# A change to a kernel

A Trainium2 kernel in raw Bass. Each change is traced through the code before it is run; then its result is given, and at the end why.

## The inputs

The reference program's inputs, by name, type and shape:

~~~text
x: float32 [8, 2048, 128]
adj: float32 [8, 2048, 2048]
L0_gnn_W: float32 [128, 128]
L0_gnn_b: float32 [128]
L1_gnn_WQ: float32 [128, 128]
L1_gnn_WK: float32 [128, 128]
L1_gnn_p: float32 [128]
L2_gnn_weight: float32 [128, 128]
L2_gnn_bias: float32 [128]
L3_gnn_W: float32 [128, 128]
L3_gnn_b: float32 [128]
~~~

## The kernel

This version passes the check below. Parts that the changes do not touch are left out, as marked.

~~~python
import concourse.bass as bass
from concourse import mybir
from contextlib import ExitStack
import numpy as np
F32 = mybir.dt.float32
F16 = mybir.dt.float16
BF16 = mybir.dt.bfloat16
I32 = mybir.dt.int32
ALU = mybir.AluOpType
ACT = mybir.ActivationFunctionType
AX = mybir.AxisListType
P = 128
BANK = 512
QUAD = 32
# ... lines 15 to 19 left out
NORM_BOUND = 1.01 * P
def halves(words):
    return words.bitcast(F16).rearrange("p (n e) -> p n e", e=2)
def build(nc, x, adj, w0, b0, wq, wk, p, w2, b2, w3, b3, out):
    B, N, D = x.shape
    T = N // P
    CHUNKS = N // BANK
    PER = BANK // P
    STEPS = T // PER
    GROUPS = QUAD
    assert D == P and T % 2 == 0 and B > 2
    N_ACT = 12
    KIND = ["D"] * GROUPS
    for a in range(N_ACT):
        KIND[(a * GROUPS + GROUPS - 2) // N_ACT] = "A"
    N_OF = {k: KIND.count(k) for k in "AD"}
    RANK = [KIND[:g].count(KIND[g]) for g in range(GROUPS)]
    assert N_OF["A"] == N_ACT
    RING = 2
    assert N_OF["A"] % RING == 0 and N_OF["D"] % RING == 0
    HALF = N // 2
    HALF_TILES = T // 2
    UNITS = 2 * T
    PIECES = 4
    RAWS = 4
    AHEAD = 1
    PLACES = T * GROUPS
# ... lines 47 to 60 stand in the diff
    q_kept = nc.dram_tensor("q_kept", (B, P, N), F32, kind="Internal").ap()
    q_pair_kept = nc.dram_tensor("q_pair_kept", (B, P, N), F32, kind="Internal").ap()
    k_kept = nc.dram_tensor("k_kept", (B * T, P, P), F32, kind="Internal").ap()
    k_pair_kept = nc.dram_tensor("k_pair_kept", (B * T, P, P), F32, kind="Internal").ap()
    with ExitStack() as ctx:
        def sb(name, shape, dt=F32):
            return ctx.enter_context(nc.sbuf_tensor(name, shape, dt))
        def sem(name):
            return ctx.enter_context(nc.semaphore(name))
        big = sb("big", [P, 8 * RING, N])
        ring = {"D": big[:, 0:4 * RING, :], "A": big[:, 4 * RING:8 * RING, :]}
        q_bufs = [sb(f"q_f32_{i}", [P, N]) for i in range(2)]
        pair_bufs = [sb(f"q_pair_{i}", [P, N]) for i in range(2)]
        k_cols = sb("k_cols", [P, 2, P])
        k_pair_cols = sb("k_pair_cols", [P, 2, P])
        att = sb("att", [P, N])
# ... lines 77 to 83 left out
        w_sb = {n: sb("w_" + n, [P, P]) for n in ("layer0", "q", "k", "layer2", "layer3")}
        bias = {n: sb("bias_" + n, [P, P]) for n in ("layer0", "layer2", "layer3")}
# ... lines 86 to 116 left out
        diag_fix = sb("diag_fix", [P, 2, T])
        diag_more = diag_fix[:, 0, :]
        deg_sum = sb("deg_sum", [P, 3, T])
        dis_new = sb("dis_new", [P, 3, T])
        dis_hold = sb("dis_hold", [P, 2, T])
        dis_use = sb("dis_use", [P, 2, T])
        dis = {"layer0": dis_new[:, 0, :], "layer2": dis_use[:, 0, :], "layer3": dis_use[:, 1, :]}
        stats = sb("stats", [P, PER, 6])
        moments = sb("moments", [P, PER, 2])
        var_eps = sb("var_eps", [P, PER])
        rstd = sb("rstd", [P, PER])
        first = sb("first", [P, 10])
        plus_half, ones, norm2, bound2 = first[:, 0:1], first[:, 1:3], first[:, 3:5], first[:, 5:6]
        bound, bound_p, unit, unit_inv = first[:, 6:7], first[:, 7:8], first[:, 8:9], first[:, 9:10]
        scale_up = sb("scale_up", [P, 1])
        bank_max = sb("bank_max", [P, CHUNKS])
        neg_max = sb("neg_max", [P, 1])
        row_sum = sb("row_sum", [P, 1])
        row_inv = sb("row_inv", [P, 1])
        att_pre = sb("att_pre", [P, 2, D])
        att_stats = sb("att_stats", [P, 6])
        att_mom = sb("att_mom", [P, 2])
        att_var = sb("att_var", [P, 1])
        att_rstd = sb("att_rstd", [P, 1])
        score = ctx.enter_context(nc.psum_tensor("score", [P, CHUNKS, BANK], F32))
        turn = [ctx.enter_context(nc.psum_tensor(f"turn{i}", [P, BANK], F32)) for i in range(2)]
        acc = [ctx.enter_context(nc.psum_tensor(f"acc{i}", [P, BANK], F32)) for i in range(2)]
        w0_loaded = sem("w0_loaded")
        weights_loaded = sem("weights_loaded")
        ident_cleared = sem("ident_cleared")
        ident_ready = sem("ident_ready")
        windows_cleared = sem("windows_cleared")
        minus_half_ready = sem("minus_half_ready")
        p_split = sem("p_split")
        unit_step = sem("unit_step")
# ... lines 152 to 163 left out
        turn_full = [sem(f"turn{k}_full") for k in range(2)]
        turn_free = [sem(f"turn{k}_free") for k in range(2)]
# ... lines 166 to 195 left out
        rows_used = {"D": sem("vector_rows_used"), "A": sem("scalar_rows_used")}
        scores_read = sem("scores_read")
        mask_loaded = sem("mask_loaded")
        mask_ready = sem("mask_ready")
        bank_scored = sem("bank_scored")
        neg_max_ready = sem("neg_max_ready")
        exp_ready = sem("exp_ready")
        weights_copied = sem("weights_copied")
        acc_full = sem("acc_full")
        acc_free = sem("acc_free")
        row_inv_ready = sem("row_inv_ready")
        att_stats_ready = sem("att_stats_ready")
        att_moments_ready = sem("att_moments_ready")
        att_variance_ready = sem("att_variance_ready")
# ... lines 210 to 215 stand in the diff
        block = ctx.enter_context(nc.Block())
# ... lines 217 to 234 stand in the diff
            return sum(has_sum_row(a, k) for a in range(FIRST, c + 1) for k in range(T) if a < c or k < t)
        LENT_ROWS = [(18, 3), (7, 3)]
# ... lines 237 to 243 stand in the diff
        OPENING, FIRST, LAST, CLOSING = -2, -1, B - 2, B - 1
        def one_of(c, *which):
            return c in which
        def block_of(c, t):
            return c * T + (T + t)
        def layer_of(c, name):
            if one_of(c, OPENING):
                return 0
            if one_of(c, CLOSING):
                return {"layer2": 3 * B - 2, "layer3": 3 * B - 1}[name]
            return c * 3 + {"layer2": 2, "layer3": 3, "layer0": 4}[name]
        def step_of(c, name, s):
            return layer_of(c, name) * STEPS + s
        def piece_of(c, name, s, i, more=0):
            return layer_of(c, name) * (STEPS * T) + (s * T + i + more)
        def side_layers(c):
# ... lines 260 to 266 stand in the diff
            done = [step_of(c, name, s) + 1 for name in side_layers(c) for s in range(STEPS)
                    if start_of(name, s) + TURNED_AT < place]
            return max(done, default=None)
        def qk_at(c, place, what):
            if one_of(c, LAST, CLOSING):
                return []
            return [s for s in range(STEPS) if place == start_of("layer0", s) + QK[what]]
        def slot_place(k):
            return k // len(SLOTS) * GROUPS + SLOTS[k % len(SLOTS)]
        def evict_place(k):
            return k // len(SLOTS) * GROUPS + EVICT[SLOTS[k % len(SLOTS)]]
        def sum_place(u):
            k = 2 * u
            return k // len(SLOTS) * GROUPS + SUM_UNIT[SLOTS[k % len(SLOTS)]]
# ... lines 281 to 284 left out
        def turn_uses(c):
            uses = []
            for place in range(PLACES):
                for k in range(2):
                    uses += [("unit", u, k) for u in units_where(c, lambda u: slot_place(2 * u + k) == place)]
                for what in ("turn", "q", "k"):
# ... lines 291 to 293 left out
        USES = {c: turn_uses(c) for c in (OPENING, FIRST, MIDDLE, LAST, CLOSING)}
        def kind_of(c):
            return c if c in (OPENING, FIRST, LAST, CLOSING) else MIDDLE
        def turn_use(c, use):
# ... lines 298 to 300 left out
            if one_of(c, FIRST):
                return opened + USES[FIRST][use]
            opened += len(USES[FIRST])
            if one_of(c, CLOSING):
                return opened + (B - 2) * len(USES[MIDDLE]) + len(USES[LAST]) + USES[CLOSING][use]
            return c * len(USES[MIDDLE]) + (opened + USES[kind_of(c)][use])
        def weight_use(m, cc):
            return m * CHUNKS + (UNITS + cc)
        def unit_of(b, u):
            return b * UNITS + u
        def gx_loads(c, name):
            if one_of(c, OPENING):
                return 1
            if one_of(c, FIRST):
                return 2
            if one_of(c, CLOSING):
                return 2 * B
            return c * 2 + {"layer2": 3, "layer0": 4}[name]
# ... lines 319 to 333 left out
        def turned_four(k):
            return turn[k][:].rearrange("p (j n) -> p j n", n=P)
        @block.sync
        def _(sp):
            sp.dma_start(w_raw, w0).then_inc(w0_loaded, 16)
            for n, v in (("q", wq), ("k", wk), ("layer2", w2), ("layer3", w3)):
                sp.dma_start(w_sb[n][:], v).then_inc(weights_loaded, 16)
            sp.dma_start(p_col[:], p.rearrange("(d a) -> d a", a=1)).then_inc(weights_loaded, 16)
            for n, v in (("layer0", b0), ("layer2", b2), ("layer3", b3)):
                sp.dma_start(bias[n][:], v.rearrange("(a d) -> a d", a=1).broadcast_to([P, D])) \
# ... lines 344 to 357 left out
            def load_raw(c, u):
                b = c + 2
                if u == 0:
# ... lines 361 to 363 left out
                    if not one_of(c, FIRST):
                        sp.wait_ge(rows_ready["D"], (c + 1) * (T * N_OF["D"]))
                        sp.wait_ge(pool_row_ready, pool_rows(c, 0))
# ... lines 367 to 372 left out
            def load_piece(c, name, s, i):
# ... lines 374 to 376 left out
                b = {"layer2": c, "layer3": c, "layer0": c + 2}[name]
                sp.dma_start(piece[:, i % PIECES, :], adj_turned[b * (STEPS * T) + (s * T + i)]) \
                    .then_inc(piece_loaded[i % PIECES], 16)
            def load_k(c, t):
                sp.wait_ge(k_stored, qk_step(c + 1, t // PER) * 16 + 16)
                sp.wait_ge(pair_stored, split_of(c + 1, t // PER, 1) * 16 + 16)
                n = block_of(c, t)
                if not one_of(c, FIRST) or t > 1:
                    for kind in "AD":
                        sp.wait_ge(rows_ready[kind], (c * T + (T + t - 1)) * N_OF[kind])
                    done = pool_rows(c, t - 1) if t > 0 else pool_rows(c - 1, T - 1)
                    if done > 0:
                        sp.wait_ge(pool_row_ready, done)
# ... lines 390 to 394 left out
            def load_x0(c, s):
                if not one_of(c, OPENING, FIRST):
# ... lines 397 to 411 left out
            def keep_x1(c):
                sp.wait_ge(layer_output, step_of(OPENING, "layer0", STEPS) if one_of(c, FIRST) else
                           c * (3 * STEPS) + 2 * STEPS)
                if not one_of(c, FIRST):
                    sp.wait_ge(acc_free, block_of(c, 0) + AHEAD)
                sp.dma_start(x1[:], gx[:]).then_inc(x1_ready, 16)
            def store_x2(m, t):
                sp.wait_ge(att_output, m + 1 + AHEAD)
                sp.dma_start(x2_kept[m], att_pre[:, t % 2, :]).then_inc(x2_stored[t % 2], 16)
            def store_qk(c, place):
                b = c + 2
                for s in qk_at(c, place, "q_store"):
                    sp.wait_ge(turn_free[1], turn_use(c, ("q", s)) + 1 + AHEAD)
                    sp.dma_start(q_kept[b, :, s * BANK:(s + 1) * BANK], q_new(c)).then_inc(q_stored, 16)
                for s in qk_at(c, place, "k_store"):
# ... lines 427 to 429 left out
                for i, what in enumerate(("q_pair_store", "k_pair_store")):
# ... lines 431 to 439 left out
            def side(c, place):
# ... lines 441 to 447 left out
                for name, s in steps_at(c, place, FIRST_LOAD_AT):
                    if s == 0 and not one_of(c, OPENING):
                        if name == "layer0":
# ... lines 451 to 455 left out
                for at in PIECES_AT:
                    for name, s in steps_at(c, place, at):
                        for i in PIECES_AT[at]:
# ... lines 459 to 461 left out
                for name, s in steps_at(c, place, STORE_AT):
                    if name == "layer3":
                        sp.wait_ge(layer_output, step_of(c, "layer3", s) + 1)
                        sp.dma_start(out[c, s * BANK:(s + 1) * BANK, :].rearrange("(t p) f -> p t f", p=P),
                                     gx[:, s * PER:(s + 1) * PER, :]).then_inc(out_stored, 16)
                if "layer2" in side_layers(c):
                    if place == X1_AT and not one_of(c, CLOSING):
                        keep_x1(c)
                    if place == X2_AT:
                        load_x2(c)
                if "layer0" in side_layers(c):
                    if not one_of(c, OPENING):
                        for s in range(STEPS):
                            if place == start_of("layer3", s) + X0_AT:
# ... lines 476 to 488 left out
            def load_q(c):
                sp.wait_ge(q_stored, qk_step(c + 1, STEPS) * 16)
                sp.wait_ge(piece_used, piece_of(c - 1, "layer0", STEPS - 1, T, AHEAD))
# ... lines 492 to 494 left out
                sp.dma_start(pairs_of(c + 1), q_pair_kept[c + 1]).then_inc(q_pair_loaded, 16)
            def attention(c):
                for place in range(PLACES):
                    t, g = divmod(place, GROUPS)
                    before = not one_of(c, FIRST) or t > 0
                    side(c, place)
                    if g == MASK_LOAD_AT:
                        if before:
                            sp.wait_ge(turn_full[0], weight_use(c * T + (T + t - 1), CHUNKS - 1) + 1)
                        sp.dma_start(att[:], rows[block_of(c, t)]).then_inc(mask_loaded, 16)
                    if g == K_LOAD_AT:
                        if t + 1 < T:
                            load_k(c, t + 1)
# ... lines 508 to 515 stand in the diff
            for s in range(STEPS):
                load_x0(OPENING, s)
            for u in range(UNITS):
                if u + RAWS < UNITS:
                    first_raw_load(u + RAWS)
            for k in range(2):
                sp.wait_ge(turn_free[k], UNITS + AHEAD)
            for m in range(T):
                sp.dma_start(turned_rows[:, m:STEPS * T:T, :], big[:, m, :].rearrange("p (s n) -> p s n", n=BANK)) \
                    .then_inc(first_turned_stored, 16)
            for place in range(PLACES):
                side(OPENING, place)
            keep_x1(FIRST)
            load_k(FIRST, 0)
            load_q(FIRST)
            attention(FIRST)
# ... lines 532 to 538 stand in the diff
        @block.gpsimd
        def _(pool):
            pool.memset(ident[:], 0.0).then_inc(ident_cleared, 1)
            pool.wait_ge(ident_cleared, 1)
            pool.affine_select(out=ident[:], in_=ident[:], compare_op=ALU.not_equal, fill=1.0, base=0,
                               pattern=[[-1, P]], channel_multiplier=1).then_inc(ident_ready, 1)
            pool.wait_ge(minus_half_ready, 1)
            pool.wait_ge(bound_ready, 2)
            pool.tensor_tensor(bound, bound2, plus_half, ALU.pow).then_inc(bound_ready, 1)
            def layer_root(c, name, s):
                n = step_of(c, name, s) + 1
                pool.wait_ge(moments_ready, n)
                pool.tensor_scalar(var_eps[:], moments[:, :, 1], EPS, None, ALU.add).then_inc(variance_ready, 1)
                pool.wait_ge(variance_ready, n)
                pool.tensor_tensor(rstd[:], var_eps[:], minus_half[:, 0:PER], ALU.pow).then_inc(rstd_ready, 1)
            def att_root(m):
                pool.wait_ge(att_moments_ready, m + 1)
# ... lines 556 to 565 stand in the diff
                pool.tensor_scalar(ring["D"][:, RANK[g] % RING * 4 + u, :], pairs_of(c + 1), 3.0e38,
                                   k_pair_cols[:, t % 2, QUAD * u + g:QUAD * u + g + 1], ALU.min, ALU.max) \
                    .then_inc(pool_row_ready, 1)
            def sum_row(c, t):
                g, u = SUM_ROW
                n = block_of(c, t)
                for name, s in sums_at(c, t):
                    pool.wait_ge(sum_begun, step_of(c, name, s) + 1)
                pool.wait_ge(q_pair_loaded, (c + 2) * 16)
                pool.wait_ge(k_loaded[t % 2], (c + 1) * (T // 2 * 32) + (t // 2 * 32 + 32))
                pool.wait_ge(rows_used["D"], n * N_OF["D"] + (RANK[g] + 1))
                pool.tensor_scalar(ring["D"][:, RANK[g] % RING * 4 + u, :], pairs_of(c + 1), 3.0e38,
                                   k_pair_cols[:, t % 2, QUAD * u + g:QUAD * u + g + 1], ALU.min, ALU.max) \
                    .then_inc(pool_sum_row_ready, 1)
# ... lines 580 to 587 left out
                    pool.tensor_tensor(dis_new[:, i, :], deg_sum[:, i, :], minus_half[:], ALU.pow).then_inc(roots_ready, 1)
            def keep_roots(c):
                pool.wait_ge(roots_ready, roots_before(c) + (1 if one_of(c, LAST) else 4))
                pool.tensor_copy(dis_use[:], dis_hold[:]).then_inc(roots_ready, 1)
            def side(c, place):
                for name, s in steps_at(c, place, ROOT_AT):
                    layer_root(c, name, s)
                if place == DIS_AT:
                    if not one_of(c, OPENING, CLOSING):
                        hold_roots(c)
                    if not one_of(c, LAST, CLOSING):
                        degree_roots(c)
                if place == KEEP_AT and not one_of(c, OPENING, CLOSING):
                    keep_roots(c)
# ... lines 602 to 613 stand in the diff
            attention(FIRST)
# ... lines 615 to 621 stand in the diff
        def _(act):
            act.wait_ge(weights_loaded, 16 * 8)
            act.wait_ge(windows_cleared, 2)
            nc.scalar.activation(p_abs[:], p_col[:], ACT.Abs).then_inc(p_split, 1)
            nc.scalar.activation(p_sign[:], p_col[:], ACT.Sign).then_inc(p_split, 1)
            act.wait_ge(w0_turned, 1)
            nc.scalar.activation(w_sb["layer0"][:], score[:, 0, 0:P], ACT.Copy).then_inc(w0_ready, 1)
            act.wait_ge(w0_ready, 1)
            def first_unit(u):
                act.wait_ge(first_raw_loaded[u % RAWS], u // RAWS * 16 + 16)
                if u > 0:
                    act.wait_ge(raw_abs_summed, u)
                nc.scalar.activation(score[:, 0:2, :].rearrange("p c n -> p (c n)"), first_raw(u), ACT.Abs,
                                     accum_out=abs_part[:, u % 2, u // 2:u // 2 + 1]).then_inc(raw_abs_summed, 1)
                act.wait_ge(turn_full[1], u + 1)
                nc.scalar.activation(first_turned(u, 1), turned_four(1), ACT.Copy).then_inc(turn_free[1], 1)
            def copy_unit(c, u, k):
# ... lines 639 to 644 left out
                nc.scalar.activation(stage(c)[:, k * BANK:(k + 1) * BANK], turn[1][:], ACT.Copy).then_inc(turn_free[1], 1)
            def sum_unit(c, u):
# ... lines 647 to 653 left out
                nc.scalar.activation(unread, raw(c), ACT.Copy,
                                     accum_out=deg_part[:, u % 2, u // 2:u // 2 + 1]).then_inc(raw_summed, 1)
                act.wait_ge(raw_summed, unit_of(c + 2, u) + 1)
                nc.scalar.activation(unread, raw(c), ACT.Abs,
                                     accum_out=abs_part[:, u % 2, u // 2:u // 2 + 1]).then_inc(raw_abs_summed, 1)
            def turn_layer(c, name, s):
# ... lines 660 to 662 left out
                summed = units_where(c, lambda u: sum_place(u) < start_of(name, s) + TURNED_AT)
# ... lines 664 to 667 left out
            def queries_keys(c, place):
                b = c + 2
                for s in qk_at(c, place, "copy"):
# ... lines 671 to 673 left out
                    act.wait_ge(turn_full[1], turn_use(c, ("turn", s)) + 1)
                    nc.scalar.activation(x1_turned(c), turn[1][:], ACT.Copy).then_inc(turn_free[1], 1)
                for s in qk_at(c, place, "q_out"):
# ... lines 677 to 679 left out
                    nc.scalar.activation(q_new(c), turn[1][:], ACT.Copy, scale=scale_up[:]).then_inc(turn_free[1], 1)
                for s in qk_at(c, place, "k_out"):
                    act.wait_ge(turn_full[1], turn_use(c, ("k", s)) + 1)
                    nc.scalar.activation(k_new(c), turn[1][:], ACT.Copy, scale=scale_up[:]).then_inc(turn_free[1], 1)
                for i, what in enumerate(("q_high", "k_high")):
                    for s in qk_at(c, place, what):
                        if s + i > 0:
                            act.wait_ge(pair_stored, split_of(b, s, i) * 16)
                        elif not one_of(c, OPENING):
                            act.wait_ge(turned_stored, unit_of(c + 1, UNITS) * 16)
                        act.wait_ge(high_ready, split_of(b, s, i) + 1)
                        nc.scalar.activation(halves(pair_new(c))[:, :, 1], high(c), ACT.Copy, scale=(1.0, -1.0)[i]) \
                            .then_inc(high_written, 1)
            def side(c, place):
                for k in range(2):
                    for u in units_where(c, lambda u: evict_place(2 * u + k) == place):
                        copy_unit(c, u, k)
                for u in units_where(c, lambda u: sum_place(u) == place):
                    sum_unit(c, u)
                for name, s in steps_at(c, place, TURNED_AT):
                    turn_layer(c, name, s)
                queries_keys(c, place)
            def exponentials(n):
                act.wait_ge(neg_max_ready, n)
                nc.scalar.activation(att[:], att[:], ACT.Exp, bias=neg_max[:], accum_out=row_sum[:]).then_inc(exp_ready, 1)
            def copy_weights(m, cc):
                act.wait_ge(turn_full[0], weight_use(m, cc) + 1)
                nc.scalar.activation(att_turned[:, cc % 2, :], turn[0][:], ACT.Copy).then_inc(turn_free[0], 1)
            def attention(c):
                for place in range(PLACES):
                    t, g = divmod(place, GROUPS)
                    before = t > 0 or not one_of(c, FIRST)
                    n = block_of(c, t)
                    if before and g == EXP_AT:
                        exponentials(n)
                    side(c, place)
                    if KIND[g] == "A":
                        if RANK[g] == 0:
                            if t == 0:
                                act.wait_ge(q_loaded, (c + 2) * 16)
                                if one_of(c, FIRST):
                                    act.wait_ge(first_turned_stored, T * 16)
# ... lines 722 to 724 left out
                        for u in range(P // QUAD):
                            if before and u == 1 and g in COPY_IN:
# ... lines 727 to 729 left out
                            ins = nc.scalar.activation(ring["A"][:, RANK[g] % RING * 4 + u, :], q_of(c + 1), ACT.Relu,
                                                       bias=k_cols[:, t % 2, QUAD * u + g:QUAD * u + g + 1])
                        ins.then_inc(rows_ready["A"], 1)
# ... lines 733 to 736 left out
            attention(FIRST)
            for c in range(B - 2):
                attention(c)
            attention(LAST)
            exponentials(B * T)
            for cc in range(CHUNKS):
                copy_weights(B * T - 1, cc)
# ... lines 744 to 746 left out
        def _(dve):
# ... lines 748 to 761 left out
            for i in range(2):
                ins = nc.vector.tensor_scalar(norm2[:, i:i + 1], acc[i][:, 0:1], NORM_BOUND, None, ALU.mult)
            ins.then_inc(bound_ready, 1)
# ... lines 765 to 774 left out
            nc.vector.reciprocal(unit_inv, unit).then_inc(unit_step, 1)
# ... lines 776 to 806 left out
            def scale_nodes(c, name, s):
                if name == "layer3":
                    dve.wait_ge(layer_output, step_of(c, "layer2", s) + 1)
                else:
                    dve.wait_ge(gx_loaded[s], gx_loads(c, name) * 16)
                if name == "layer0":
# ... lines 813 to 817 left out
                if name == "layer2":
# ... lines 819 to 823 left out
            def add_bias(c, name, s):
                dve.wait_ge(gs_ready, layer_of(c, name) * STEPS + STEPS)
                tiles = slice(s * PER, (s + 1) * PER)
                nc.vector.tensor_tensor(gx[:, tiles, :], gx[:, tiles, :],
                                        bias[name][:].rearrange("p (a f) -> p a f", a=1).broadcast_to([P, PER, D]),
                                        ALU.add).then_inc(biased, 1)
            def sum_layer(c, name, s):
# ... lines 831 to 833 left out
                for j in range(PER):
                    t = s * PER + j
                    ins = nc.vector.scalar_tensor_tensor(out=gx[:, t, :], in0=acc[0][:, j * P:(j + 1) * P],
                                                         scalar=dis[name][:, t:t + 1], in1=gx[:, t, :],
                                                         op0=ALU.mult, op1=ALU.add)
                    if j == 0:
                        ins.then_inc(sum_begun, 1)
                ins.then_inc(layer_summed, 1)
                dve.wait_ge(layer_summed, n)
                for j in range(PER):
                    ins = nc.vector.bn_stats(stats[:, j, :], gx[:, s * PER + j, :])
                ins.then_inc(stats_ready, 1)
# ... lines 846 to 848 left out
                for j in range(PER):
                    ins = nc.vector.bn_aggr(moments[:, j, :], stats[:, j, :])
                ins.then_inc(moments_ready, 1)
            def norm_layer(c, name, s):
                dve.wait_ge(rstd_ready, step_of(c, name, s) + 1)
                for j in range(PER):
                    t = s * PER + j
                    ins = nc.vector.tensor_scalar(gx[:, t, :], gx[:, t, :], moments[:, j, 0:1], rstd[:, j:j + 1],
                                                  ALU.subtract, ALU.mult)
                ins.then_inc(layer_output, 1)
# ... lines 859 to 874 left out
            def side(c, place):
                for name in side_layers(c):
                    for s in range(STEPS):
                        if place == start_of(name, 0) + SCALE_AT[name][s]:
                            scale_nodes(c, name, s)
                for name, s in steps_at(c, place, BIAS_AT):
                    add_bias(c, name, s)
                for name, s in steps_at(c, place, SUM_AT):
                    sum_layer(c, name, s)
                for name, s in steps_at(c, place, NORM_OUT_AT):
# ... lines 885 to 887 left out
                for i, what in enumerate(("q_split", "k_split")):
                    for s in qk_at(c, place, what):
                        split(c, s, i)
            def mask(n):
                dve.wait_ge(mask_loaded, n * 16 + 16)
                nc.vector.tensor_scalar(att[:], att[:], 0.0, NEG_INF, ALU.is_le, ALU.mult).then_inc(mask_ready, 1)
            def masked_scores(n):
                dve.wait_ge(mask_ready, n)
                for cc in range(CHUNKS):
                    if cc < CHUNKS - 1:
                        dve.wait_ge(bank_scored, n * (CHUNKS - 1) + (cc + 2 - CHUNKS))
                    else:
                        dve.wait_ge(rows_used[KIND[-1]], scored(n))
                    part = att[:, cc * BANK:(cc + 1) * BANK]
                    nc.vector.tensor_tensor_reduce(out=part, in0=score[:, cc, :], in1=part,
                                                   scale=1.0, scalar=-3.0e38, op0=ALU.add, op1=ALU.max,
# ... lines 904 to 910 stand in the diff
                dve.wait_ge(x2_stored[t % 2], b * (T // 2 * 16) + (t // 2 * 16 + AHEAD))
                dve.wait_ge(acc_full, m + 1)
                nc.vector.scalar_tensor_tensor(out=att_pre[:, t % 2, :], in0=acc[0][:, 0:D], scalar=row_inv[:],
                                               in1=x1[:, t, :], op0=ALU.mult, op1=ALU.add).then_inc(acc_free, 1)
                dve.wait_ge(acc_free, m + 1 + AHEAD)
                nc.vector.bn_stats(att_stats[:], att_pre[:, t % 2, :]).then_inc(att_stats_ready, 1)
# ... lines 917 to 923 stand in the diff
            def attention(c):
                for place in range(PLACES):
# ... lines 926 to 940 stand in the diff
                            nc.vector.tensor_scalar(ring["A"][:, RANK[g] % RING * 4 + u, :], pairs_of(c + 1),
                                                    k_pair_cols[:, t % 2, QUAD * u + g:QUAD * u + g + 1],
                                                    None, ALU.max).then_inc(lent_row_ready, 1)
                    if KIND[g] == "D":
                        if RANK[g] == 0:
                            if t == 0:
                                dve.wait_ge(q_pair_loaded, (c + 2) * 16)
                                if one_of(c, FIRST):
                                    dve.wait_ge(first_turned_stored, T * 16)
                                    dve.wait_ge(piece_used, STEPS * T + AHEAD)
                            dve.wait_ge(k_loaded[t % 2], (c + 1) * (T // 2 * 32) + (t // 2 * 32 + 32))
                        dve.wait_ge(rows_used["D"], n * N_OF["D"] + (RANK[g] + 1))
# ... lines 953 to 965 stand in the diff
            for place in range(PLACES):
                side(OPENING, place)
            attention(FIRST)
            for c in range(B - 2):
# ... lines 970 to 977 stand in the diff
        def _(pe):
            for k in range(2):
                pe.sem_inc(turn_free[k], AHEAD)
                pe.sem_inc(x2_stored[k], AHEAD)
            for ahead in (layer_turned, acc_free, att_output, out_stored, piece_used):
                pe.sem_inc(ahead, AHEAD)
            for kind in "AD":
                pe.sem_inc(rows_used[kind], RING)
            pe.sem_inc(scores_read, CHUNKS)
            pe.wait_ge(ident_ready, 1)
            pe.wait_ge(w0_loaded, 16)
            nc.tensor.transpose(score[:, 0, 0:P], w_raw, ident[:]).then_inc(w0_turned, 1)
            pe.wait_ge(w0_ready, 1)
            pe.wait_ge(weights_loaded, 16 * 8)
            pe.wait_ge(squares_ready, 2)
            pe.wait_ge(minus_half_ready, 1)
            for i in range(2):
                ins = nc.tensor.matmul(acc[i][:, 0:2], squares[:, i, :], ones, start=True, stop=True)
            ins.then_inc(norms_ready, 1)
            pe.wait_ge(scale_ready, 1)
            def turn_four(k, src):
                for j in range(PER):
                    ins = nc.tensor.transpose(turn[k][:, j * P:(j + 1) * P], src(j), ident[:])
                ins.then_inc(turn_full[k], 1)
# ... lines 1002 to 1031 left out
            def project(c, name, s):
# ... lines 1033 to 1036 left out
                if one_of(c, CLOSING):
                    pe.wait_ge(acc_free, B * T + AHEAD)
                elif not one_of(c, OPENING):
                    pe.wait_ge(acc_free, block_of(c, BLOCK[name] + s) + AHEAD)
                for j in range(PER):
                    ins = nc.tensor.matmul(acc[0][:, j * P:(j + 1) * P], y_turned[:, j * P:(j + 1) * P], w_sb[name][:],
                                           start=True, stop=True)
                ins.then_inc(layer_projected, 1)
            def queries_keys(c, place):
                for s in qk_at(c, place, "turn"):
                    pe.wait_ge(layer_output, step_of(c, "layer0", s) + 1)
                    pe.wait_ge(turn_free[1], turn_use(c, ("turn", s)) + AHEAD)
                    turn_four(1, lambda j: gx[:, s * PER + j, :])
                for name in ("q", "k"):
                    for s in qk_at(c, place, name):
                        pe.wait_ge(turn_free[1], turn_use(c, (name, s)) + AHEAD)
                        nc.tensor.matmul(turn[1][:], w_sb[name][:], x1_turned(c), start=True, stop=True) \
                            .then_inc(turn_full[1], 1)
            def side(c, place):
# ... lines 1056 to 1058 left out
                for name, s in steps_at(c, place, PROJECT_AT):
                    project(c, name, s)
                queries_keys(c, place)
                for name, s in steps_at(c, place, SELF_AT):
                    if name != "layer3":
                        add_self(c, name, s)
                for at in PIECES_AT:
                    for name, s in steps_at(c, place, at):
                        for i in PIECES_AT[at]:
                            add_piece(c, name, s, i)
            def turn_weights(m, cc):
                pe.wait_ge(turn_free[0], weight_use(m, cc) + AHEAD)
                turn_four(0, lambda j: att[:, (cc * PER + j) * P:(cc * PER + j + 1) * P])
            def weigh(m, cc, steps=None):
                pe.wait_ge(turn_free[0], weight_use(m, cc) + 1 + AHEAD)
                if cc == 0:
                    pe.wait_ge(acc_free, m + AHEAD)
                    if steps is not None:
                        pe.wait_ge(layer_summed, steps)
                for j in range(PER):
                    ins = nc.tensor.matmul(acc[0][:, 0:D], att_turned[:, cc % 2, j * P:(j + 1) * P], x1[:, cc * PER + j, :],
                                           start=(cc == 0 and j == 0), stop=(cc == CHUNKS - 1 and j == PER - 1))
                if cc == CHUNKS - 1:
# ... lines 1082 to 1089 stand in the diff
                lent = [u for h, u in lent_rows(c, t) if h == g]
                if lent:
                    pe.wait_ge(lent_row_ready, lent_before(c, t, g) + 1)
                for cc in range(CHUNKS):
                    if g == 0:
                        pe.wait_ge(scores_read, n * CHUNKS + (cc + 1))
                    for part in range(2 if kind == "D" or lent else 1):
                        for u in range(P // QUAD):
                            pair = kind == "D" or u in lent
                            if part == 1 and not pair:
                                continue
                            row = ring[kind][:, RANK[g] % RING * 4 + u, :]
                            row = halves(row)[:, cc * BANK:(cc + 1) * BANK, part] if pair else \
                                row[:, cc * BANK:(cc + 1) * BANK]
                            ins = nc.tensor.matmul(score[QUAD * u:QUAD * (u + 1), cc, :],
                                                   (unit_window if pair else sign_window)[:, QUAD - 1 - g:2 * QUAD - 1 - g],
                                                   row, start=(g == 0 and part == 0),
                                                   stop=(g == GROUPS - 1 and (not pair or part == 1)),
                                                   tile_position=(0, QUAD * u))
                    if g == GROUPS - 1 and cc < CHUNKS - 1:
                        ins.then_inc(bank_scored, 1)
                ins.then_inc(rows_used[kind], 1)
            def attention(c):
                for place in range(PLACES):
                    t, g = divmod(place, GROUPS)
                    before = t > 0 or not one_of(c, FIRST)
                    m = c * T + (T + t - 1)
                    if before and g in TURN_AT:
                        if TURN_AT[g] == 0:
                            pe.wait_ge(exp_ready, m + 1)
                        turn_weights(m, TURN_AT[g])
                    if before and g in MULTIPLY_AT:
# ... lines 1122 to 1130 left out
            attention(FIRST)
            for c in range(B - 2):
                attention(c)
            attention(LAST)
            pe.wait_ge(exp_ready, B * T)
            turn_weights(B * T - 1, 0)
            for cc in range(CHUNKS):
                if cc + 1 < CHUNKS:
                    turn_weights(B * T - 1, cc + 1)
                weigh(B * T - 1, cc)
# ... lines 1141 to 1163 left out
~~~

## The check

Each version is built for the chip and then run in the instruction-level simulator with its race detector on. The run must end, and the outputs must be finite and agree with the reference within bounds. A version can fail by a data race, a semaphore race, a deadlock, NaN or inf, wrong values, a read of memory that it has not written, or a refusal by the build. The simulator fills memory that was never written with NaN and refuses most reads of bytes that still belong to an earlier tile.

## Change 1, to the kernel above

~~~diff
--- before.py
+++ after.py
@@ -47,14 +47,14 @@
     SLOTS = [0, 6, 10, 14, 18, 23, 28]
     EVICT = {0: 4, 6: 9, 10: 13, 14: 17, 18: 22, 23: 27, 28: 31}
     SUM_UNIT = {0: 3, 6: 8, 10: 12, 14: 16, 18: 21, 23: 25, 28: 33}
-    BLOCK = {"layer2": 2, "layer3": 6, "layer0": 10}
-    PIECES_AT = {-4: [0, 1, 2], 0: [3, 4, 5], 1: [6], 4: [7], 10: [8, 9], 14: [10], 18: [11], 23: [12, 13, 14, 15]}
-    SELF_AT, TURNED_AT, PROJECT_AT, SUM_AT, ROOT_AT, NORM_OUT_AT, STORE_AT = 18, 28, 28, 31, 33, 40, 41
-    SCALE_AT = {"layer2": [-25, -20, -15, -10], "layer3": [-5, -3, -1, 11], "layer0": [-5, -3, -1, 16]}
+    BLOCK, STEP_SHIFT = {"layer2": 2, "layer3": 6, "layer0": 10}, 8
+    PIECES_AT = {-4: [0, 1], 0: [2], 2: [3], 6: [4], 10: [5], 15: [6, 7, 8], 20: [9, 10, 11], 24: [12, 13, 14], 25: [15]}
+    SELF_AT, TURNED_AT, PROJECT_AT, SUM_AT, ROOT_AT, NORM_OUT_AT, STORE_AT = 15, 28, 28, 31, 33, 37, 38
+    SCALE_AT = {"layer2": [-17, -14, -11, -8], "layer3": [-5, -3, -1, 11], "layer0": [-5, -3, -1, 16]}
     BIAS_AT, FIRST_LOAD_AT = 20, -8
-    QK = {"turn": 46, "copy": 49, "q": 50, "q_out": 54, "k": 55, "q_store": 56, "q_split": 58, "k_out": 59,
-          "q_high": 61, "k_store": 61, "q_pair_store": 62, "k_split": 76, "k_high": 78, "k_pair_store": 79}
-    X1_AT, X2_AT, X0_AT = 28, 34, 45
+    QK = {"turn": 47, "copy": 50, "q": 52, "q_out": 55, "k": 56, "q_store": 57, "q_split": 59, "k_out": 60,
+          "q_high": 62, "k_store": 62, "q_pair_store": 63, "k_split": 68, "k_high": 70, "k_pair_store": 71}
+    X1_AT, X2_AT, X0_AT = 35, 40, 45
     DIAG_AT, DEGREE_AT, DIS_AT, KEEP_AT = 9 * GROUPS - 16, 9 * GROUPS + 8, 9 * GROUPS + 9, 11 * GROUPS + 9
     adj_turned = nc.dram_tensor("adj_turned", (B * STEPS * T, P, BANK), F32, kind="Internal").ap()
     x2_kept = nc.dram_tensor("x2_kept", (B * T, P, D), F32, kind="Internal").ap()
@@ -210,6 +210,7 @@
         att_rstd_ready = sem("att_rstd_ready")
         att_output = sem("att_output")
         pool_row_ready = sem("pool_row_ready")
+        window_open = sem("window_open")
         lent_row_ready = sem("lent_row_ready")
         sum_begun = sem("sum_begun")
         pool_sum_row_ready = sem("pool_sum_row_ready")
@@ -217,18 +218,22 @@
         TURN_AT = {6: 0, 10: 1, 14: 2, 18: 3}
         COPY_IN = {10: 0, 13: 1, 18: 2, 23: 3}
         MULTIPLY_AT = {10: 0, 14: 1, 18: 2, 23: 3}
-        MASK_AT, EXP_AT, NORM_AT, OUTPUT_AT = 24, 5, 27, 30
+        MASK_AT, EXP_AT, OUTPUT_AT = 24, 5, 6
         MASK_LOAD_AT, K_LOAD_AT = 19, 21
         def masked_at(t):
             return (1, 1)
-        POOL_ROW = (1, 3)
+        POOL_ROWS = [(1, 3), (3, 3)]
         def has_pool_row(c, t):
             return t > 0 or not one_of(c, FIRST)
         def pool_rows(c, t):
-            return max(c * T + (T + t - 1), 0)
-        SUM_ROW = (30, 3)
+            return max(c * T + (T + t - 1), 0) * len(POOL_ROWS)
+        def pool_rows_before(g):
+            return sum(h < g for h, _ in POOL_ROWS)
+        def has_norm(c, t):
+            return block_of(c, t) > 1
+        SUM_ROW = ((SUM_AT + STEP_SHIFT - 1) % GROUPS, 3)
         def sums_at(c, t):
-            return steps_at(c, t * GROUPS + SUM_AT, SUM_AT)
+            return steps_at(c, t * GROUPS + SUM_ROW[0] + 1, SUM_AT)
         def has_sum_row(c, t):
             return len(sums_at(c, t)) > 0
         def sum_rows(c, t):
@@ -237,7 +242,7 @@
         def lent_rows(c, t):
             if not units_where(c, lambda u: slot_place(2 * u) // GROUPS == t):
                 return []
-            return LENT_ROWS[:1 if steps_at(c, t * GROUPS + SELF_AT, SELF_AT) else 2]
+            return LENT_ROWS[:1 if steps_at(c, t * GROUPS + STEP_SHIFT, 0) else 2]
         def lent_before(c, t, g):
             return sum(len(lent_rows(a, k)) for a in range(FIRST, c + 1) for k in range(T) if a < c or k < t) + \
                 sum(h < g for h, _ in lent_rows(c, t))
@@ -260,7 +265,7 @@
             return (["layer2", "layer3"] if not one_of(c, OPENING, FIRST) else []) + \
                 (["layer0"] if not one_of(c, LAST, CLOSING) else [])
         def start_of(name, s):
-            return (BLOCK[name] + s) * GROUPS
+            return (BLOCK[name] + s) * GROUPS + STEP_SHIFT
         def steps_at(c, place, at):
             return [(name, s) for name in side_layers(c) for s in range(STEPS) if place == start_of(name, s) + at]
         def steps_turned(c, place):
@@ -508,8 +513,8 @@
                         elif not one_of(c, LAST):
                             load_k(c + 1, 0)
                             load_q(c + 1)
-                    if before and g == OUTPUT_AT + 1:
-                        store_x2(c * T + (T + t - 1), (t - 1) % 2)
+                    if block_of(c, t) > 1 and g == OUTPUT_AT + 1:
+                        store_x2(block_of(c, t) - 2, t % 2)
             sp.dma_start(diag[:], diagonals[0], allow_slow_non_contiguous=True).then_inc(diag_loaded, 16)
             for u in range(RAWS):
                 first_raw_load(u)
@@ -532,7 +537,8 @@
             for c in range(B - 2):
                 attention(c)
             attention(LAST)
-            store_x2(B * T - 1, 1)
+            for m in (B * T - 2, B * T - 1):
+                store_x2(m, m % 2)
             for place in range(PLACES):
                 side(CLOSING, place)
             sp.wait_ge(out_stored, B * STEPS * 16 + AHEAD)
@@ -556,10 +562,9 @@
                 pool.tensor_scalar(att_var[:], att_mom[:, 1:2], EPS, None, ALU.add).then_inc(att_variance_ready, 1)
                 pool.wait_ge(att_variance_ready, m + 1)
                 pool.tensor_tensor(att_rstd[:], att_var[:], minus_half[:, 0:1], ALU.pow).then_inc(att_rstd_ready, 1)
-            def row(c, t):
-                g, u = POOL_ROW
+            def row(c, t, g, u):
                 n = block_of(c, t)
-                pool.wait_ge(scores_read, block_of(c, t) * CHUNKS + 1)
+                pool.wait_ge(window_open, n)
                 pool.wait_ge(q_pair_loaded, (c + 2) * 16)
                 pool.wait_ge(k_loaded[t % 2], (c + 1) * (T // 2 * 32) + (t // 2 * 32 + 32))
                 pool.wait_ge(rows_used["D"], n * N_OF["D"] + (RANK[g] + 1))
@@ -602,12 +607,13 @@
             def attention(c):
                 for place in range(PLACES):
                     t, g = divmod(place, GROUPS)
-                    if g == POOL_ROW[0] and has_pool_row(c, t):
-                        row(c, t)
+                    if g == POOL_ROWS[0][0] and has_pool_row(c, t):
+                        for at in POOL_ROWS:
+                            row(c, t, *at)
+                        if has_norm(c, t):
+                            att_root(block_of(c, t) - 2)
                     if g == SUM_ROW[0] and has_sum_row(c, t):
                         sum_row(c, t)
-                    if g == NORM_AT and (t > 0 or not one_of(c, FIRST)):
-                        att_root(c * T + (T + t - 1))
                     side(c, place)
             for place in range(PLACES):
                 side(OPENING, place)
@@ -615,7 +621,8 @@
             for c in range(B - 2):
                 attention(c)
             attention(LAST)
-            att_root(B * T - 1)
+            for m in (B * T - 2, B * T - 1):
+                att_root(m)
             for place in range(PLACES):
                 side(CLOSING, place)
         @block.scalar
@@ -904,7 +911,8 @@
                                                    accum_out=bank_max[:, cc:cc + 1]).then_inc(scores_read, 1)
                 dve.wait_ge(scores_read, n * CHUNKS + CHUNKS)
                 nc.vector.tensor_reduce(neg_max[:], bank_max[:], AX.X, ALU.max, negate=True).then_inc(neg_max_ready, 1)
-            def norm_inputs(m, b, t):
+            def norm_inputs(m):
+                b, t = divmod(m, T)
                 dve.wait_ge(exp_ready, m + 1)
                 nc.vector.reciprocal(row_inv[:], row_sum[:]).then_inc(row_inv_ready, 1)
                 dve.wait_ge(row_inv_ready, m + 1)
@@ -917,7 +925,8 @@
                 dve.wait_ge(att_stats_ready, m + 1)
                 dve.wait_ge(att_output, m + AHEAD)
                 nc.vector.bn_aggr(att_mom[:], att_stats[:]).then_inc(att_moments_ready, 1)
-            def att_out(m, t):
+            def att_out(m):
+                t = m % T
                 dve.wait_ge(att_rstd_ready, m + 1)
                 nc.vector.tensor_scalar(att_pre[:, t % 2, :], att_pre[:, t % 2, :],
                                         att_mom[:, 0:1], att_rstd[:], ALU.subtract, ALU.mult).then_inc(att_output, 1)
@@ -926,15 +935,11 @@
                     t, g = divmod(place, GROUPS)
                     before = t > 0 or not one_of(c, FIRST)
                     n = block_of(c, t)
-                    if before and g == NORM_AT:
-                        norm_inputs(c * T + (T + t - 1), c + 1 if t > 0 else c, (t - 1) % T)
-                    if before and g == OUTPUT_AT:
-                        att_out(c * T + (T + t - 1), (t - 1) % T)
+                    if has_norm(c, t) and g == OUTPUT_AT:
+                        att_out(n - 2)
                     if g == MASK_AT:
                         mask(n)
                     side(c, place)
-                    if before and (g, 0) == masked_at(t):
-                        masked_scores(n)
                     for h, u in lent_rows(c, t):
                         if h == g:
                             dve.wait_ge(rows_used["A"], n * N_OF["A"] + (RANK[g] + 1))
@@ -953,13 +958,17 @@
                         for u in range(P // QUAD):
                             if before and u > 0 and (g, u) == masked_at(t):
                                 masked_scores(n)
-                            if (g, u) == POOL_ROW and has_pool_row(c, t):
+                                if has_norm(c, t):
+                                    norm_inputs(n - 2)
+                            if (g, u) in POOL_ROWS and has_pool_row(c, t):
                                 continue
                             if (g, u) == SUM_ROW and has_sum_row(c, t):
                                 continue
                             ins = nc.vector.tensor_scalar(ring["D"][:, RANK[g] % RING * 4 + u, :], pairs_of(c + 1),
                                                           k_pair_cols[:, t % 2, QUAD * u + g:QUAD * u + g + 1],
                                                           None, ALU.max)
+                            if before and (g, u + 1) == masked_at(t):
+                                ins.then_inc(window_open, 1)
                         ins.then_inc(rows_ready["D"], 1)
             for u in range(UNITS):
                 first_unit(u)
@@ -970,8 +979,9 @@
                 attention(c)
             attention(LAST)
             masked_scores(B * T)
-            norm_inputs(B * T - 1, B - 1, T - 1)
-            att_out(B * T - 1, T - 1)
+            for m in (B * T - 2, B * T - 1):
+                norm_inputs(m)
+                att_out(m)
             for place in range(PLACES):
                 side(CLOSING, place)
         @block.tensor
@@ -1082,8 +1092,8 @@
                     ins.then_inc(acc_full, 1)
             def score_rows(c, t, g):
                 kind, n = KIND[g], block_of(c, t)
-                if g == POOL_ROW[0] and has_pool_row(c, t):
-                    pe.wait_ge(pool_row_ready, pool_rows(c, t) + 1)
+                if g in [h for h, _ in POOL_ROWS] and has_pool_row(c, t):
+                    pe.wait_ge(pool_row_ready, pool_rows(c, t) + pool_rows_before(g) + 1)
                 if g == SUM_ROW[0] and has_sum_row(c, t):
                     pe.wait_ge(pool_sum_row_ready, sum_rows(c, t) + 1)
                 pe.wait_ge(rows_ready[kind], n * N_OF[kind] + (RANK[g] + 1))
~~~

### Trace

1. Hunks in order.
- Placement tables: `STEP_SHIFT` 8, new `PIECES_AT`, `SELF_AT`, `NORM_OUT_AT`, `QK`, `X1_AT`, `X2_AT`.
- New semaphore `window_open`.
- `NORM_AT` removed, `OUTPUT_AT` 30 to 6; `POOL_ROWS` holds two rows; `has_norm` is new, `SUM_ROW`, `sums_at` altered.
- `lent_rows` tests another place; `start_of` adds the shift.
- SP: `store_x2` moves one block later, with two stores at the tail.
- Pool: `row` waits `window_open`; two rows per block; `att_root` follows them for block n-2.
- DVE: `norm_inputs(n - 2)` now stands right after `masked_scores(n)`; `att_out(n - 2)` at g=6; one `window_open` increment; the tail handles two blocks.
- PE: `score_rows` waits for the pool rows by count.

2. Kinds. `(a*32+30)//12` gives A rows at g = 2, 5, 7, 10, 13, 15, 18, 21, 23, 26, 29, 31, so D holds g = 0, 1, 3, 4 and so on. Both pool rows are D rows: g=1 has rank 1 (slot 1) and g=3 has rank 2 (slot 0). `SUM_ROW[0]` is (31+8-1)%32 = 6, rank 4, also D. At g=6, `sums_at` asks for steps at t*32+7, and start+31 is (BLOCK+s)*32+39, which is g=7 of the next block. This agrees.

3. Can `window_open` stall? The increment sits on (g,u)=(1,0) when `before` holds, once per block from block 1, so it reaches n in block n. Neither pool row is (1,0), so no `continue` skips it. Pool waits for n, and DVE reaches (1,0) without waiting on this block's pool rows. PE needs `pool_rows(c,t)` = 2(n-1), plus 0 or 1, plus 1: for n=1, counts 1 and 2; for n=2, 3 and 4. Two increments are made per block. The counts close.

4. Pool order in block n: row (1,3), row (3,3), then `att_root(n-2)`, which needs `att_moments_ready` n-1. Row (3,3) needs `rows_used["D"]` n*20+3, that is, with RING=2 in advance, row rank 0 of block n used by PE. PE's g=0 row needs `scores_read` from `masked_scores(n)` at DVE (1,1). DVE gets there without the pool. `att_out(n-2)` at g=6 comes after both. No cycle appears here.

5. `acc[0]`. `weigh(n-1)` at g=10 of block n waits for `acc_free` (n-1)+AHEAD, the release by `norm_inputs(n-2)` at g=1 of block n. `project` for step s runs at start+28 = (BLOCK+s)*32+36, g=4 of the following block n', and waits for `acc_free` (n'-1)+AHEAD, the release for block n'-2. `sum_layer` is at g=7, before the weigh at g=10, which may also wait for `layer_summed`. The bank passes in order.

6. `x1` and `att_pre`. `keep_x1` at place 35 (block 1 of c, g=3) waits for `acc_free` `block_of(c,0)+AHEAD`, the release for the last block of the previous graph, made at g=1 of that same block. `store_x2(n-2)` at g=7 waits for `att_output` n-1+AHEAD, from g=6. `norm_inputs` waits for `x2_stored` before it overwrites the slot. These close.

7. `row_sum` has a single column, `[P, 1]`. Its writer is ACT: `act.wait_ge(neg_max_ready, n)`, then `activation(att, att, ACT.Exp, ..., accum_out=row_sum[:])`. Its reader is DVE: `dve.wait_ge(exp_ready, m + 1)`, then `reciprocal(row_inv[:], row_sum[:])`.

8. Block n=2 by hand. DVE at (1,1) runs `masked_scores(2)`, whose `tensor_reduce` raises `neg_max_ready` to 2. Only afterwards does it run `norm_inputs(0)`, which waits for `exp_ready` 1 and reads the `row_sum` of block 0. ACT at `EXP_AT` = 5 calls `exponentials(2)`, which waits only for `neg_max_ready` 2 and overwrites `row_sum` with block 1's sums. Does anything place the reciprocal before that overwrite? Not `neg_max_ready`: it is posted by an earlier DVE instruction. Before the change, `norm_inputs` for block n-1 ran at g=27, ahead of the `masked_scores` that released the next exponential; that order is gone.

9. Could another ACT wait before g=5 supply the order? The first DVE increments after the reciprocal in block n are `row_inv_ready`, `acc_free`, `att_stats_ready`, `att_moments_ready` and `rows_ready["D"]` for g=1. The ACT row at g=2 waits for `rows_used["A"]`, which with RING=2 in advance concerns the previous block's rows. The copies due at g=4 use turns that PE makes at place 0, before its g=1 rows need the later `rows_ready`. `exponentials` precedes ACT's own row at g=5. Some lines in `copy_unit`, `sum_unit` and the A row are left out, so the middle blocks rest on the printed waits.

10. The tail removes most of that doubt. ACT runs `attention(LAST)` and then `exponentials(B * T)`, whose only wait is `neg_max_ready` B*T. DVE runs `masked_scores(B * T)`, which posts that value, then `norm_inputs(B*T-2)`, whose reciprocal needs only `exp_ready` B*T-1 and reads `row_sum`. Every ACT instruction before this exponential belongs to `attention(LAST)` or comes before it. None can have waited on work that DVE does after `masked_scores(B*T)`, since `masked_scores(B*T)` itself waits for `rows_used[KIND[-1]]`, PE's use of ACT's last row (g=31). Read and overwrite are unordered, and the Trainium skill's overview says engines run in parallel and synchronise only through semaphores, unsynchronised access to the same memory being a real hazard.

11. `neg_max` and `att` for comparison. `masked_scores(n+1)` rewrites `neg_max` while `exponentials(n)` reads it. `mask(n)` precedes it and waits for `mask_loaded`, whose DMA waits for `turn_full[0]` of the last weight turn of block n-1, and PE began those turns after `exp_ready` n. That closes, so `row_sum` is the one buffer left exposed.

12. Ranking. The counts for `window_open`, the pool rows, `acc[0]`, `x1` and `att_pre` hold. The fault is the write-after-read on `row_sum`, first from block 2 and certain in the tail. In time the short reciprocal may well beat the end of the long exponential, so values could stay right, but the ordering is missing on every schedule and a race detector should report it. The forecast is a data race between DVE's `reciprocal` and ACT's `accum_out`.

Verdict before the run: it fails with a data race (chance of passing: 5 in 100).

### Result

The version failed with a data race.

~~~text
RaceCondition: Single-core race (core 0)
WRITE(row_sum) without proper synchronization with prior op READ(row_sum) which is DVE instruction #365, but this WRITE is only synchronized with DVE instructions through #364.
Prior Instruction I-22279 : DVE Reciprocal wait:S[exp_ready]>=1 out=[dt.float32@row_inv_set:[[1, 128], [1, 1]]] in=[dt.float32@row_sum_set:[[1, 128], [1, 1]]]  update:S[row_inv_ready]++1
Current Instruction I-9779 : ACT Activation wait:S[neg_max_ready]>=2 out=[dt.float32@att_set:[[2048, 128], [1, 2048]], dt.float32@row_sum_set:[[1, 128], [1, 1]]] in=[dt.float32@att_set:[[2048, 128], [1, 2048]], dt.float32@neg_max_set:[[1, 128], [1, 1]], 1, 0] func=ActivationFunctionType.Exp  update:S[exp_ready]++1
~~~

## Trying a fix

Step 8 found it: DVE #365, the reciprocal behind `exp_ready` >= 1, reads `row_sum`; the exponential behind `neg_max_ready` >= 2 is ordered only through #364. It must also wait for `row_inv_ready` n-1, which covers the tail of step 10 and needs no second column.

~~~diff
--- before.py
+++ after.py
@@ -709,4 +709,6 @@
             def exponentials(n):
                 act.wait_ge(neg_max_ready, n)
+                if n > 1:
+                    act.wait_ge(row_inv_ready, n - 1)
                 nc.scalar.activation(att[:], att[:], ACT.Exp, bias=neg_max[:], accum_out=row_sum[:]).then_inc(exp_ready, 1)
             def copy_weights(m, cc):
~~~

`norm_inputs(n - 2)` raises `row_inv_ready` to n-1 when its reciprocal has read `row_sum`, so the exponential follows that read. The reciprocal needs only `exp_ready` n-1, an earlier exponential, so no cycle appears; in the tail the counts are B*T-1 and equally reachable. No space is added and DVE alone raises the semaphore. The remaining risk is a second fault in the moved places or left-out waits, which this race hid; the printed counts make that the smaller chance. Chance of passing: 85 in 100.

The patched version passed the check.

The run confirms that the wait for `row_inv_ready` n-1 puts the read before the overwrite and brings no deadlock; the patched version was not run on a chip. It cures the fault. What it gives up is that the exponential may no longer start before that reciprocal has finished. Placing the reciprocal ahead of the `tensor_reduce` that raises `neg_max_ready` should also order the read, but that was not run.

## Why change 1 failed

The rule, from the message, is that a write must be ordered behind the prior read by another engine. Before the change, DVE's program order together with the exponential's wait for `neg_max_ready` protected these lines: `norm_inputs` for block n-1 stood at g = 27, ahead of the `masked_scores(n + 1)` that released the next exponential.

The Trainium skill's architecture overview calls unsynchronised access by two engines to the same memory a real hazard, so a chip is exposed too. Whether the short reciprocal would lose to the exponential was not run.

The trace in hindsight. Step 8 decided it, naming block 2 and exactly the two waits that the message shows. Step 10 argued the same pair for the tail, which the message does not reach. The counts recheck: twelve A rows, D ranks 1, 2 and 4 at g = 1, 3 and 6, pool rows 2(n-1), `acc_free` at n-1+AHEAD.

Step 9 rests on left-out lines of the ACT row, `copy_unit` and `sum_unit`, and step 5 on the left-out call of `weigh`. The result settles step 9's doubt for block 2: no earlier ACT wait gave the order. Step 12's guess that the reciprocal may win in time stays not run. The patched version passed, which bears out steps 3 to 6 and 11 in the simulator.

To carry over. When a consumer is moved behind the instruction that releases the producer's next write, check each buffer that this write reuses, small accumulator outputs included, for a wait that places the read before that write.
